# A change to a kernel

A Trainium2 kernel in raw Bass. Each change is traced through the code before it is run; then its result is given, and at the end why.

## The inputs

From the reference program:

~~~python
kernel_name = 'mk_adaln_d1_jaxref_r2_8aa7f7'
_drawn_inputs = setup_inputs
def setup_inputs(seed: int=0):
    np.random.seed(seed)
    _w = jnp.asarray
    def _L0_attn_setup():
        import jax, jax.numpy as jnp
        import numpy as np
        B, S, E, H = (2, 1024, 1024, 16)
        D = E // H
        key = jax.random.key(seed)
        ks = jax.random.split(key, 5)
        scale = 0.02
        return {'x': jax.random.normal(ks[0], (B, S, E), dtype=jnp.float32), 'Wq': jax.random.normal(ks[1], (E, E), dtype=jnp.float32) * scale, 'Wk': jax.random.normal(ks[2], (E, E), dtype=jnp.float32) * scale, 'Wv': jax.random.normal(ks[3], (E, E), dtype=jnp.float32) * scale, 'Wo': jax.random.normal(ks[4], (E, E), dtype=jnp.float32) * scale, 'bo': jnp.zeros((E,), dtype=jnp.float32)}
    _L0_attn_in = _L0_attn_setup()
    def _L0_ffn_setup():
        import jax, jax.numpy as jnp
        import numpy as np
        K = 2
        SCALING = 16.0 / 16.0
        key = jax.random.key(seed)
        ks = jax.random.split(key, 7)
        B, T, D, O, E, R = (2, 2048, 1024, 1024, 8, 16)
        return {'x': jax.random.normal(ks[0], (B, T, D), dtype=jnp.float32), 'W': jax.random.normal(ks[1], (O, D), dtype=jnp.float32) * (1.0 / np.sqrt(D)), 'b': jax.random.normal(ks[2], (O,), dtype=jnp.float32) * 0.02, 'lora_A': jax.random.normal(ks[3], (E, R, D), dtype=jnp.float32) * (1.0 / np.sqrt(D)), 'lora_B': jax.random.normal(ks[4], (E, O, R), dtype=jnp.float32) * 0.02, 'gate_w': jax.random.normal(ks[5], (E, D), dtype=jnp.float32) * 0.02, 'gate_b': jax.random.normal(ks[6], (E,), dtype=jnp.float32) * 0.02}
    _L0_ffn_in = _L0_ffn_setup()
    _L0_c = _w((lambda *s: np.random.randn(*s).astype(np.float32) * 0.05)(4, 1024))
    _L0_wmod = _w((lambda *s: np.random.randn(*s).astype(np.float32) * 0.05)(1024, 6 * 1024) * 1024 ** (-0.5))
    _d = {'L0_attn_x': _L0_attn_in['x'], 'L0_attn_Wq': _L0_attn_in['Wq'], 'L0_attn_Wk': _L0_attn_in['Wk'], 'L0_attn_Wv': _L0_attn_in['Wv'], 'L0_attn_Wo': _L0_attn_in['Wo'], 'L0_attn_bo': _L0_attn_in['bo'], 'L0_ffn_W': _L0_ffn_in['W'], 'L0_ffn_b': _L0_ffn_in['b'], 'L0_ffn_lora_A': _L0_ffn_in['lora_A'], 'L0_ffn_lora_B': _L0_ffn_in['lora_B'], 'L0_ffn_gate_w': _L0_ffn_in['gate_w'], 'L0_ffn_gate_b': _L0_ffn_in['gate_b'], 'L0_c': _L0_c, 'L0_wmod': _L0_wmod}
    _x0 = _d['L0_attn_x']
    _d['L0_attn_x'] = jax.random.normal(jax.random.fold_in(jax.random.key(seed), 1), (4, 1024, 1024), dtype=_x0.dtype)
    del _x0
    return _d
def setup_inputs(seed=0):
    import zlib
    import numpy as np
    out = dict(_drawn_inputs(seed))
    spreads = {'L0_attn_bo': (0.0, 1.046)}
    factors = {'L0_attn_Wq': 8.0,
     'L0_attn_Wk': 8.0,
     'L0_attn_Wv': 5.798,
     'L0_attn_Wo': 5.807,
     'L0_ffn_b': 37.982,
     'L0_ffn_lora_A': 4.06,
     'L0_ffn_lora_B': 4.047,
     'L0_ffn_gate_w': 4.643,
     'L0_ffn_gate_b': 43.445}
    for name, (base, spread) in spreads.items():
        noise = np.random.default_rng([zlib.crc32(name.encode()), seed]).standard_normal(out[name].shape)
        drawn = base * np.exp(spread * noise) if base else spread * noise
        out[name] = jnp.asarray(drawn.astype(out[name].dtype))
    for name, factor in factors.items():
        out[name] = (out[name] * factor).astype(out[name].dtype)
    return out
~~~

## The kernel

This version passes the check below. Parts that the changes do not touch are left out, as marked.

~~~python
from contextlib import ExitStack
import concourse.bass as bass
from concourse import mybir
F32 = mybir.dt.float32
F32R = mybir.dt.float32r
BF16 = mybir.dt.bfloat16
I32 = mybir.dt.int32
U32 = mybir.dt.uint32
ALU = mybir.AluOpType
ACT = mybir.ActivationFunctionType
AX = mybir.AxisListType
P = 128
B, S, E = 4, 1024, 1024
H = 16
D = E // H
KT = E // P
TT = S // P
PAIRS = H // 2
NE, R = 8, 16
NAG = NE * R + NE
HALF = 512
EPS = 1e-5
QSCALE = D ** -0.5
MASKED = -3.0e38
RSQRT_MAGIC = 0x5F3759DF
NEWTON = 4
EARLY, LATE = (0, 1, 3, 4), (2, 5)
UNITS = 2 * TT
def unit_chunks(u):
    t = u % TT
    return [(k0, min(4, t + 1 - k0)) for k0 in range(0, t + 1, 4)]
CHUNK0 = [sum(len(unit_chunks(v)) for v in range(u)) for u in range(UNITS + 1)]
CHUNKS = CHUNK0[UNITS]
GROUPS = UNITS // 2
ZUNITS = 6
ZMM = KT * 3
SLOTS = UNITS + 3
LN_CHUNKS = 2 * KT
STAT_CHUNKS = 2 * TT
LATE_W = 2 * P
LATE_N = len(LATE) * E // LATE_W
LATE_RING = 4
LATE_SPLIT = {slot: n for n, slot in enumerate((3, 4, 5, 6, 8, 9, 11, 12))}
LATE_MM = {slot + 2: n for slot, n in LATE_SPLIT.items()}
WO_PLAN = {slot: k for k, slot in enumerate((7, 10, 13, 14, 15, 16, 17, 18))}
LN_FIRST, LN_END = 7, 15
PLAIN = [(0,(8,8,8)),(3,(8,8,8)),(6,(8,8,8)),(9,(7,7,10)),(12,(7,8,9)),(15,(9,8,7))]
ALONE = [(SLOTS + i, (24,)) for i in range(ZUNITS)]
AFTER_NORM = [(15, (12, 12)), (17, (12, 12))] + [(SLOTS + i, (24,)) for i in range(4)]
def parts_of(plan, slot):
    return [(unit, sum(counts[:slot - first]), sum(counts[:slot - first + 1]))
            for unit, (first, counts) in enumerate(plan) if 0 <= slot - first < len(counts)]
def second_bank(plan, unit):
    return plan[unit][0] >= SLOTS and unit % 2 == 0
def slots_of(plan):
    return max(SLOTS, plan[-1][0] + len(plan[-1][1]))
def slot_of(plan, unit):
    return plan[unit][0] + len(plan[unit][1]) - 1
assert all(sum(counts) == ZMM for plan in (PLAIN, ALONE, AFTER_NORM) for _, counts in plan)
def norm_statistics(eng, step, tiles, st, dm, mean, rstd, v, half_v, t):
    sums = mean
    spread = sums.rearrange("p (t o) -> p t o", o=1).broadcast_to([P, tiles, 4])
    step(eng.tensor_reduce(sums, st[:, :, :, 1], AX.X, ALU.add))
    step(eng.scalar_tensor_tensor(out=dm, in0=spread, scalar=0.25, in1=st[:, :, :, 1],
                                  op0=ALU.mult, op1=ALU.subtract))
    eng.tensor_scalar(mean, sums, 0.25, None, ALU.mult)
    step(eng.tensor_tensor(dm, dm, dm, ALU.mult))
# ... lines 68 to 73 left out
    for _ in range(NEWTON):
        if tiles == 1:
            step(eng.scalar_tensor_tensor(out=t, in0=rstd, scalar=half_v, in1=rstd, op0=ALU.mult, op1=ALU.mult))
        else:
            step(eng.tensor_tensor(t, rstd, rstd, ALU.mult))
            step(eng.tensor_tensor(t, t, half_v, ALU.mult))
        step(eng.scalar_tensor_tensor(out=rstd, in0=t, scalar=1.5, in1=rstd, op0=ALU.subtract, op1=ALU.mult))
def stat_steps(tiles):
    return 8 + (2 if tiles == 1 else 3) * NEWTON
def modulate(pe, out, c_split, w_hi, w_lo):
    for k in range(KT):
        pe.matmul(out, c_split[:, k, :], w_hi[:, k, :], start=k == 0, stop=False)
        last = pe.matmul(out, c_split[:, k, :], w_lo[:, k, :], start=False, stop=k == KT - 1)
    return last
def sum_transposed(pe, out, rows, select):
    for tile in range(rows.shape[1] // P):
        last = pe.matmul(out[:, tile, :], rows[:, tile * P:(tile + 1) * P], select, start=True, stop=True)
    return last
def modulation_weights(wmod, vector, part, width):
    c0 = vector * E + part * width
    return wmod[:, c0:c0 + width].rearrange("(k p) n -> p k n", p=P)
def modulation_phase(nc, x, cT, wmod, c_split, select, mod_cols, identf, xn, ring_at):
    CH = 2 * len(EARLY)
    RING = 4
    with ExitStack() as ctx:
        def sb(name, shape, dt=F32):
            return ctx.enter_context(nc.sbuf_tensor(name, shape, dt))
        def sem(name):
            return ctx.enter_context(nc.semaphore(name))
# ... lines 103 to 111 left out
        psR = ctx.enter_context(nc.psum_tensor("psR", [P, 2, HALF], F32))
        psM = ctx.enter_context(nc.psum_tensor("psM", [P, len(EARLY), KT, B], F32))
# ... lines 114 to 124 left out
        def _(sp):
            sp.dma_start(c_in[:, :, :], cT).then_inc(c_loaded, 16)
            for half in range(2):
                sp.dma_start(xn[:, 4 * half:4 * half + 4, :],
                             x.rearrange("b (t p) e -> b p t e", p=P)[0][:, 4 * half:4 * half + 4, :]
                             ).then_inc(x_loaded[half], 16)
            for n in range(CH):
                if n >= RING:
                    sp.wait_ge(chunk_done, n - RING + 1)
                sp.dma_start(w_in[:, n % RING, :, :], modulation_weights(wmod, EARLY[n // 2], n % 2, HALF)
                             ).then_inc(w_loaded[n % RING], 16)
        def split_lo(eng, n):
            eng.wait_ge(w_hi_done, n + 1)
            eng.tensor_tensor(out=w_lo[:, n % RING, :, :], in0=w_in[:, n % RING, :, :],
                              in1=w_hi[:, n % RING, :, :].bitcast(F32), op=ALU.subtract).then_inc(w_lo_done[n % 2], 1)
        @block.gpsimd
        def _(pool):
            pool.memset(identf[:, :], 0.0).then_inc(ident_zeroed, 1)
            pool.wait_ge(ident_zeroed, 1)
            pool.affine_select(out=identf[:, :], in_=identf[:, :], compare_op=ALU.not_equal, fill=1.0,
                               base=0, pattern=[[-1, P]], channel_multiplier=1).then_inc(ident_ready, 1)
            pool.wait_ge(ident_ready, 1)
            pool.tensor_tensor(out=select[:, 0:B], in0=identf[0:2 * B, 0:B], in1=identf[0:2 * B, B:2 * B], op=ALU.add
                               ).then_inc(select_ready, 1)
            for n in range(0, CH, 2):
                split_lo(pool, n)
# ... lines 151 to 182 left out
        def _(dve):
            chain = [0]
            def step(ins):
                chain[0] += 1
                ins.then_inc(dve_chain, 1)
                dve.wait_ge(dve_chain, chain[0])
# ... lines 189 to 205 left out
            for t in range(TT):
                dve.tensor_scalar(xn[:, t, :], xn[:, t, :], mean[:, t:t + 1], rstd[:, t:t + 1],
                                  ALU.subtract, ALU.mult).then_inc(all_written, 1)
            for n in range(1, CH, 2):
                split_lo(dve, n)
# ... lines 211 to 215 left out
def attention_phase(nc, x, wqkv, wmod, c_split, select, mod_cols, identf, gate_rows, ctxT, wo, Wo, wo_at, arena_at, xn, nb=B):
    with ExitStack() as ctx:
        def sb(name, shape, dt=F32):
            return ctx.enter_context(nc.sbuf_tensor(name, shape, dt))
        def sem(name):
            return ctx.enter_context(nc.semaphore(name))
        BYTES = 4 * 2 * S
# ... lines 223 to 233 left out
        W = [sb("W_hi", [P, 3, KT, P], F32R), sb("W_lo", [P, 3, KT, P], F32R)]
# ... lines 235 to 238 left out
        PT = [[sb(f"PT_{part}{g}", [P, 6 + 2 * g, 2 * P], F32R) for part in ("hi", "lo")] for g in range(2)]
# ... lines 240 to 256 left out
        def psum(name, shape):
            return ctx.enter_context(nc.psum_tensor(name, shape, F32))
# ... lines 259 to 284 left out
        def wait_norm_lo(eng, b, n):
            if isinstance(b, int):
                eng.wait_ge(ln0_lo[0], (n + 1) // 2)
                if n > 1:
                    eng.wait_ge(ln0_lo[1], n // 2)
            else:
                eng.wait_ge(lnlo_done, b * LN_CHUNKS + (n - LN_CHUNKS))
        def val(hk, per, n):
            h, k = hk
            return h * (2 * per) + (k * per + max(n, 0))
        def nxt(hk):
            return (hk[0], hk[1] + 1)
        def prev(hk):
            return (hk[0], hk[1] - 1)
# ... lines 299 to 301 left out
            def batch(b, last):
                with eng.Fori(0, 3) as c:
                    h = eng.snap(4 * b + c)
                    step((h, 0), (h, 1), 2 * c + 2, True)
                    step((h, 1), (h, 2), 2 * c + 3, True)
                h = 4 * b + 3
                step((h, 0), (h, 1), 0, not last, stats=None if last else b + 1)
                if last:
                    step((h, 1), None, None, False)
                else:
                    step((h, 1), (4 * b + 4, 0), 1, True, norm=b + 1)
# ... lines 313 to 318 left out
        def _(sp):
            def load_w(hk, pair, part):
                n = 3 * hk[1] + part
                if not (isinstance(hk[0], int) and val(hk, 3, part) < 2):
                    sp.wait_ge(w_ready, val(hk, 3, part - 1) if part else val(prev(hk), 3, 2))
                sp.dma_start(W_in[:, n % 2, :, :], wqkv[bass.ds(pair, 1), part, :, :, :] if not isinstance(pair, int)
                             else wqkv[pair:pair + 1, part, :, :, :]).then_inc(w_in[n % 2], 16)
            def load_x(b):
                xt = x.rearrange("b (t p) e -> b p t e", p=P)
                sp.wait_ge(ctx_done, b * (PAIRS * GROUPS) - GROUPS)
                for half in range(2):
                    sp.dma_start(xn[:, 4 * half:4 * half + 4, :],
                                 xt[bass.ds(b, 1)].rearrange("o p t e -> (o p) t e")[:, 4 * half:4 * half + 4, :]
                                 ).then_inc(x_in[half], 16)
            def load_wo(k):
                sp.dma_start(Wo_in[:, k:k + 2, :], wo[:, k:k + 2, :]).then_inc(wo_in[k // 2], 16)
# ... lines 335 to 373 left out
        def late_split_lo(eng, n):
            eng.wait_ge(late_hi, n + 1)
            i = n % LATE_RING
            eng.tensor_tensor(out=l_lo[i][:, :, :], in0=l_in[i][:, :, :], in1=l_hi[i][:, :, :].bitcast(F32),
                              op=ALU.subtract).then_inc(late_lo[n % 2], 1)
        def norm_lo(eng, b, n, bufs, signal):
            half, k = n // KT, n % KT
            c = slice(half * HALF, (half + 1) * HALF)
            eng.wait_ge(lnhi_done, b * LN_CHUNKS + n + 1)
            eng.tensor_tensor(out=hT[1][:, k, c], in0=bufs[n % len(bufs)][:, :], in1=hT[0][:, k, c].bitcast(F32),
                              op=ALU.subtract).then_inc(signal, 1)
        @block.gpsimd
        def _(pool):
# ... lines 387 to 394 left out
            def split_w(hk, part):
                n = 3 * hk[1] + part
                pool.wait_ge(w_in[n % 2], hk[0] * 48 + 16 * (n // 2 + 1))
                if not (isinstance(hk[0], int) and hk == (0, 0)):
                    pool.wait_ge(z_done, val(prev(hk), ZUNITS, 2 * part + 2))
                pool.tensor_tensor(out=W[0][:, part, :, :], in0=W_in[:, n % 2, :, :],
                                   in1=one[:, 0:1].rearrange("p (a b) -> p a b", a=1).broadcast_to([P, KT, P]),
                                   op=ALU.mult).then_inc(whi_done, 1)
                pool.wait_ge(whi_done, val(hk, 3, part + 1))
                pool.tensor_tensor(out=W[1][:, part, :, :], in0=W_in[:, n % 2, :, :],
                                   in1=W[0][:, part, :, :].bitcast(F32), op=ALU.subtract).then_inc(w_ready, 1)
            def layer_norm(b):
                split_w((0, 0), 0)
                for n in range(0, LN_CHUNKS, 2):
                    norm_lo(pool, b, n, hn0, ln0_lo[0])
                split_w((0, 0), 1)
                split_w((0, 0), 2)
            def step(att, proj, wnext, prefetch, stats=None, norm=None):
# ... lines 413 to 418 left out
                if proj is None:
                    for j in range(SLOTS):
                        if j in LATE_SPLIT and LATE_SPLIT[j] % 2 == 0:
                            late_split_lo(pool, LATE_SPLIT[j])
                        if j in WO_PLAN:
                            k = WO_PLAN[j]
                            pool.wait_ge(wo_hi, k + 1)
                            pool.tensor_tensor(out=Wo_lo[:, k, :], in0=Wo_in[:, k, :],
                                               in1=Wo_hi[:, k, :].bitcast(F32), op=ALU.subtract).then_inc(wo_lo, 1)
                    pool.wait_ge(wo_lo, KT)
            run(pool, layer_norm, step)
# ... lines 430 to 450 left out
            def transposes(att, u):
                pe.wait_ge(norm_done, val(att, UNITS, u + 1))
                for n, (k0, nk) in enumerate(unit_chunks(u), CHUNK0[u]):
                    if n >= 2:
                        pe.wait_ge(ptlo_done, val(att, CHUNKS, n - 1))
                    for i in range(nk):
                        last = pe.transpose(psT[n % 2][:, i * P:(i + 1) * P],
                                            Pb[:, u % 2, (k0 + i) * P:(k0 + i + 1) * P], identf[:, :])
                    last.then_inc(tp_done, 1)
# ... lines 460 to 490 left out
            def v_transposes(proj, half, ctx_seen):
                pe.wait_ge(zs_done, val(proj, ZUNITS, 5 + half))
                if ctx_seen is not None:
                    pe.wait_ge(ctx_done, ctx_seen)
                pe.wait_ge(vlo_done, val(proj, 2, half))
                for i in range(4):
                    last = pe.transpose(psPV[:, i * P:(i + 1) * P], Zs[:, i * P:(i + 1) * P], identf[:, :])
                last.then_inc(vt_done, 1)
            def norm_chunk(b, n, banks):
                half, k = n // KT, n % KT
                if n % KT == 0 and not isinstance(b, int):
                    pe.wait_ge(xnorm_done, b * TT + (4 * half + 4 - TT))
                if not isinstance(b, int) or b * LN_CHUNKS + n + 1 > len(banks):
                    pe.wait_ge(lnaff_done, b * LN_CHUNKS + n - len(banks) + 1)
                for i in range(4):
                    last = pe.transpose(banks[n % len(banks)][:, i * P:(i + 1) * P],
                                        xn[:, 4 * half + i, k * P:(k + 1) * P], identf[:, :])
                last.then_inc(lnt_done, 1)
            def layer_norm(b):
                for n in range(LN_CHUNKS):
                    norm_chunk(b, n, psT)
# ... lines 512 to 542 left out
            def late_products(n):
                if n == 0:
                    pe.wait_ge(zs_done, ZUNITS * nb * PAIRS)
                else:
                    pe.wait_ge(late_rows, n)
                pe.wait_ge(late_lo[n % 2], n // 2 + 1)
                i = n % LATE_RING
                modulate(pe, psZ[0:2 * B, 0:LATE_W], c_split, l_hi[i], l_lo[i]).then_inc(late_done, 1)
            def late_columns(n):
                pe.wait_ge(late_rows, n + 1)
                tiles = LATE_W // P
                sum_transposed(pe, late_gates[:, n * tiles:(n + 1) * tiles, :], g_mod[:, :], select[:, 0:B]
                               ).then_inc(late_cols, 1)
# ... lines 556 to 561 left out
        def _(act):
            def pt_hi(att, u):
                g = u // 2
                hi = PT[g % 2][0]
                for n, (k0, nk) in enumerate(unit_chunks(u), CHUNK0[u]):
                    act.wait_ge(tp_done, val(att, CHUNKS, n + 1))
                    if g >= 2:
                        act.wait_ge(pv_done, val(att, GROUPS, g - 1))
                    q = (u % 2) * P
                    act.activation(hi[:, k0:k0 + nk, q:q + P],
                                   psT[n % 2][:, 0:nk * P].rearrange("p (k q) -> p k q", q=P), ACT.Copy
                                   ).then_inc(pthi_done, 1)
            def exps(att, u):
                n = (u % TT + 1) * P
                act.wait_ge(max_done, val(att, UNITS, u + 1))
                if u >= 2:
                    act.wait_ge(tp_done, val(att, CHUNKS, CHUNK0[u - 1]))
                act.activation(Pb[:, u % 2, 0:n], psS[u % 2][:, 0:n], ACT.Exp, bias=negmax[:, u:u + 1],
                               accum_out=rowsum[:, u:u + 1]).then_inc(exp_done, 1)
            def context_lo(att, g):
                act.wait_ge(pv_done, val(att, GROUPS, g + 1))
                if g:
                    act.wait_ge(ctx_done, val(att, GROUPS, g))
                act.activation(ctx_lo[:, :], psPV[D:P, 0:2 * P], ACT.Copy).then_inc(ctxlo_done, 1)
            def copy_z(proj, unit, norm, plan):
                act.wait_ge(z_done, val(proj, ZUNITS, unit + 1))
                if unit == 0:
                    act.wait_ge(vt_done, val(proj, 2, 0))
                    if norm is not None:
                        wait_norm_lo(act, norm, LN_CHUNKS)
                elif unit == 5:
                    act.wait_ge(vt_done, val(proj, 2, 1))
                else:
                    act.wait_ge(qklo_done, val(proj, 8, 2 * unit))
                act.activation(Zs[:, :], (psT[0] if second_bank(plan, unit) else psZ)[:, :], ACT.Copy).then_inc(zs_done, 1)
            def qk_hi(proj, unit):
                par, c = proj[1] % 2, slice((unit % 2) * HALF, (unit % 2 + 1) * HALF)
                dst = (Qs if unit < 2 else Ks)[par]
                act.wait_ge(zs_done, val(proj, ZUNITS, unit + 1))
                for head in range(2):
                    rows = slice(head * D, (head + 1) * D)
                    act.activation(dst[rows, head, c], Zs[rows, :], ACT.Copy, scale=QSCALE if unit < 2 else 1.0
                                   ).then_inc(qkhi_done, 1)
            def v_hi(proj, half):
                act.wait_ge(vt_done, val(proj, 2, half + 1))
                act.activation(Vs[proj[1] % 2][:, :, 4 * half:4 * half + 4, 0:D],
                               psPV[:, :].rearrange("p (t h d) -> p h t d", h=2, d=D), ACT.Copy
                               ).then_inc(vhi_done, 1)
            def norm_affine(b, n, banks, bufs):
                k = n % KT
                act.wait_ge(lnt_done, b * LN_CHUNKS + n + 1)
                if n >= len(bufs):
                    wait_norm_lo(act, b, n + 1 - len(bufs))
                act.activation(bufs[n % len(bufs)][:, :], banks[n % len(banks)][:, :], ACT.Identity,
                               bias=modb[:, 0, k:k + 1], scale=modb[:, 1, k:k + 1]).then_inc(lnaff_done, 1)
            def layer_norm(b):
                act.wait_ge(modb_done, b + 1)
                for n in range(LN_CHUNKS):
                    norm_affine(b, n, psT, hn0)
            def load_chunk(b, n):
                if n:
                    act.wait_ge(xc_used, b * STAT_CHUNKS + n - STAT_CHUNKS)
                src = x.rearrange("b (t p) e -> b t p e", p=P)
                src = src[b:b + 1] if isinstance(b, int) else src[bass.ds(b, 1)]
                act.dma_start(hn[1][:, :], src[:, n // 2, :, (n % 2) * HALF:(n % 2 + 1) * HALF]
                              .rearrange("o p e -> (o p) e")).then_inc(xc_in, 16)
# ... lines 628 to 677 left out
        def _(dve):
            def row_max(att, u):
                dve.wait_ge(scores_done, val(att, UNITS, u + 1))
                dve.tensor_reduce(negmax[:, u:u + 1], psS[u % 2][:, 0:(u % TT + 1) * P], AX.X, ALU.max,
                                  negate=True).then_inc(max_done, 1)
            def invert(att, u):
                dve.wait_ge(exp_done, val(att, UNITS, u + 1))
                dve.reciprocal(rinv[:, u:u + 1], rowsum[:, u:u + 1]).then_inc(rinv_done, 1)
            def normalize(att, u):
                n = (u % TT + 1) * P
                dve.wait_ge(rinv_done, val(att, UNITS, u + 1))
                dve.tensor_scalar(Pb[:, u % 2, 0:n], Pb[:, u % 2, 0:n], rinv[:, u:u + 1], None, ALU.mult
                                  ).then_inc(norm_done, 1)
            def pt_lo(att, u):
                hi, lo = PT[(u // 2) % 2]
                for n, (k0, nk) in enumerate(unit_chunks(u), CHUNK0[u]):
                    dve.wait_ge(pthi_done, val(att, CHUNKS, n + 1))
                    q = (u % 2) * P
                    dve.tensor_tensor(lo[:, k0:k0 + nk, q:q + P],
                                      psT[n % 2][:, 0:nk * P].rearrange("p (k q) -> p k q", q=P),
                                      hi[:, k0:k0 + nk, q:q + P].bitcast(F32), ALU.subtract
                                      ).then_inc(ptlo_done, 1)
            def context_sum(att, g):
                head, gg = g // 4, g % 4
                dve.wait_ge(ctxlo_done, val(att, GROUPS, g + 1))
                if g == 0:
                    dve.wait_ge(ctx_out, val(att, 16, 16))
                dve.tensor_tensor(ctxs[head * D:(head + 1) * D, gg * 2 * P:(gg + 1) * 2 * P],
                                  psPV[0:D, 0:2 * P], ctx_lo[:, :], ALU.add).then_inc(ctx_done, 1)
# ... lines 707 to 720 left out
            def v_lo(proj, half):
                v = Vs[proj[1] % 2][:, :, 4 * half:4 * half + 4, :]
                dve.wait_ge(vhi_done, val(proj, 2, half + 1))
                dve.tensor_tensor(v[:, :, :, D:2 * D], psPV[:, :].rearrange("p (t h d) -> p h t d", h=2, d=D),
                                  v[:, :, :, 0:D].bitcast(F32), ALU.subtract).then_inc(vlo_done, 1)
            def norm_chain(b):
                count = [0]
                def chain(ins):
                    count[0] += 1
                    ins.then_inc(st_done, 1)
                    dve.wait_ge(st_done, b * stat_steps(TT) + (count[0] - stat_steps(TT)))
                return chain
            def piece_statistics(b, n):
                dve.wait_ge(xc_in, b * (16 * STAT_CHUNKS) + 16 * (n + 1 - STAT_CHUNKS))
                ins = dve.bn_stats(st[:, n // 2, 2 * (n % 2):2 * (n % 2) + 2, :].rearrange("p a c -> p (a c)"),
                                   hn[1][:, :])
                ins.then_inc(xc_used, 1)
            def statistics(b, chain):
                norm_statistics(dve, chain, TT, st[:, :, :, :], dm[:, :, :], mean[:, :], rstd[:, :],
                                var[:, :], hvar[:, :], rtmp[:, :])
            def columns(b):
                bs = slice(b, b + 1) if isinstance(b, int) else bass.ds(b, 1)
                dve.tensor_copy(modb[:, :, :], mod_cols[:, 0:2, :, bs].rearrange("p v k o -> p v (k o)")
                                ).then_inc(modb_done, 1)
            def normalize_x(b, t):
                if t % 4 == 0:
                    dve.wait_ge(x_in[t // 4], b * 16)
                dve.tensor_scalar(xn[:, t, :], xn[:, t, :], mean[:, t:t + 1], rstd[:, t:t + 1],
                                  ALU.subtract, ALU.mult).then_inc(xnorm_done, 1)
            def norm_hi(b, n, bufs):
                half, k = n // KT, n % KT
                dve.wait_ge(lnaff_done, b * LN_CHUNKS + n + 1)
                dve.tensor_copy(hT[0][:, k, half * HALF:(half + 1) * HALF],
                                bufs[n % len(bufs)][:, :]).then_inc(lnhi_done, 1)
            def layer_norm(b):
                columns(b)
                for n in range(LN_CHUNKS):
                    norm_hi(b, n, hn0)
                    if n % 2:
                        norm_lo(dve, b, n, hn0, ln0_lo[1])
# ... lines 761 to 813 left out
            dve.scalar_tensor_tensor(out=g_abs[:, :, :, :], in0=g_sign[:, :, :, :], scalar=1.0, in1=g_abs[:, :, :, :],
                                     op0=ALU.subtract, op1=ALU.mult).then_inc(gate_chain, 1)
def feed_forward_phase(nc, x, ctxT, gate_rows, mod_cols, identf, Wo, w, lb, bo, bw, gate_b, out, nb=B):
    tiles = nb * TT
    with ExitStack() as ctx:
        def sb(name, shape, dt=F32):
            return ctx.enter_context(nc.sbuf_tensor(name, shape, dt))
        def sem(name):
            return ctx.enter_context(nc.semaphore(name))
        def split_pair(name, shape):
            hi = sb(name + "_hi", shape, F32R)
            at = nc.sbuf_base
            sb(name + "_bytes", shape)
            lo = nc.alloc_sbuf_tensor_at(name + "_lo", shape, F32R, offset=at)
            return hi, lo, nc.alloc_sbuf_tensor_at(name + "_in", shape, F32, offset=at)
        Wo_hi, Wo_lo, _ = Wo
        Ww_hi, Ww_lo, Ww_in = split_pair("Ww", [P, KT, E + NAG])
        LB_hi, LB_lo, LB_in = split_pair("LB", [P, E])
        ctx_in = sb("ctx_in", [P, 2, KT, P])
        c_hi, c_lo = sb("c_hi", [P, KT, P], F32R), sb("c_lo", [P, KT, P], F32R)
# ... lines 834 to 841 left out
        xaT_hi, xaT_lo = sb("xaT_hi", [P, P], F32R), sb("xaT_lo", [P, P], F32R)
        iota_i, iota = sb("iota_i", [P, NE], I32), sb("iota", [P, NE])
        logits, top, topi, topf = sb("logits", [P, NE]), sb("top", [P, 8]), sb("topi", [P, 8], U32), sb("topf", [P, 8])
        first, gates = sb("first", [P, NE]), sb("gates", [P, NE])
# ... lines 846 to 849 left out
        def psum(name, shape):
            return ctx.enter_context(nc.psum_tensor(name, shape, F32))
# ... lines 852 to 854 left out
        FC = [(0, 388), (388, 776), (776, E + NAG)]
        psA = psF[:, 2 * HALF + E - FC[2][0]:2 * HALF + FC[2][1] - FC[2][0]]
        ww_in = [sem(f"ww_in{i}") for i in range(4)]
        lb_in, rows_in = sem("lb_in"), sem("rows_in")
        ww_hi, ww_ready = sem("ww_hi"), sem("ww_ready")
        iota_done, iota_ready = sem("iota_done"), sem("iota_ready")
        c_in, x_in = [sem("c_in0"), sem("c_in1")], [sem("xt_in0"), sem("xt_in1")]
        out_done = [sem("out_done0"), sem("out_done1")]
        ga_in, gb_in = sem("ga_in"), sem("gb_in")
        chi_done, clo_done, o_done, po_free, x1_done = (
            sem("chi_done"), sem("clo_done"), sem("o_done"), sem("po_free"), sem("x1_done"))
        x1_chain, xn_done, xt_done, aff_done, h2hi_done, h2lo_done, modb_done = (
            sem("x1_chain"), sem("xn2_done"), sem("xt_done"), sem("aff_done"), sem("h2hi_done"),
# ... lines 868 to 875 left out
        def val(t, per, n):
            m, k = t
            return m * (2 * per) + (k * per + n)
        def uses(t, per=16):
            m, k = t
            return m * per + (k // 2 + 1) * per
        def add(t, n):
            return (t[0], t[1] + n)
        def number(t):
            return t[0] * 2 + t[1]
        def run(eng, head, body, tail):
            head()
            def batch(b, last):
                with eng.Fori(0, 3) as c:
                    m = eng.snap(4 * b + c)
                    body((m, 0), b, b)
                    body((m, 1), b, b)
                m = 4 * b + 3
                body((m, 0), b, b)
                if last:
                    tail((m, 1), b)
                else:
                    body((m, 1), b, b + 1)
            if nb > 1:
                with eng.Fori(0, nb - 1) as b:
                    batch(b, False)
            batch(nb - 1, True)
        def weight_lo(eng, k):
            eng.wait_ge(ww_hi, k + 1)
            eng.tensor_tensor(out=Ww_lo[:, k, :], in0=Ww_in[:, k, :], in1=Ww_hi[:, k, :].bitcast(F32),
                              op=ALU.subtract).then_inc(ww_ready, 1)
        def new_batch(t, b, b2):
            return b2 is not b
        @block.sync
        def _(sp):
            xf = x.rearrange("b (t p) e -> (b t) p e", p=P)
            of = out.rearrange("b (t p) e -> (b t) p e", p=P)
            def load_ctx(t, b, tile):
                c = ctxT.rearrange("(b k) p t -> b p k t", k=KT)
                c = c[b] if isinstance(b, int) else c[bass.ds(b, 1)].rearrange("o p k t -> (o p) k t")
                src = c[:, :, tile * P:(tile + 1) * P] if isinstance(tile, int) else c[:, :, bass.ds(tile * P, P)]
                sp.dma_start(ctx_in[:, t[1] % 2, :, :], src).then_inc(c_in[t[1] % 2], 16)
            def load_x(t):
                n = number(t)
                src = xf[n] if isinstance(n, int) else xf[bass.ds(n, 1)].rearrange("o p e -> (o p) e")
                sp.dma_start(xt[:, t[1] % 2, :], src).then_inc(x_in[t[1] % 2], 16)
            def load_gate(b, which, dst, s):
                src = gate_rows[which, :, b:b + 1, :] if isinstance(b, int) else gate_rows[which, :, bass.ds(b, 1), :]
                sp.dma_start(dst[:, :].rearrange("p (t e) -> p t e", e=P),
                             src.rearrange("t o p -> o t p").broadcast_to([P, KT, P])).then_inc(s, 16)
            load_ctx((0, 0), 0, 0)
            for i in range(2):
                sp.dma_start(Ww_in[:, 2 * i:2 * i + 2, :], w[:, 2 * i:2 * i + 2, :]).then_inc(ww_in[i], 16)
            for dst, src in ((bo_b, bo), (bw_b, bw)):
                sp.dma_start(dst[:, :], src.broadcast_to([P, E])).then_inc(rows_in, 16)
            sp.dma_start(gate_bb[:, :], gate_b.broadcast_to([P, NE])).then_inc(rows_in, 16)
            load_x((0, 0))
            load_gate(0, 0, ga, ga_in)
            load_gate(0, 1, gb, gb_in)
            for i in range(2, 4):
                sp.dma_start(Ww_in[:, 2 * i:2 * i + 2, :], w[:, 2 * i:2 * i + 2, :]).then_inc(ww_in[i], 16)
            sp.dma_start(LB_in[:, :], lb).then_inc(lb_in, 16)
            load_ctx((0, 1), 0, 1)
            load_x((0, 1))
            def store(t):
                sp.wait_ge(y_done, val(t, 1, 2))
                n = number(t)
                dst = of[n] if isinstance(n, int) else of[bass.ds(n, 1)].rearrange("o p e -> (o p) e")
                sp.dma_start(dst, xt[:, t[1] % 2, :]).then_inc(out_done[t[1] % 2], 16)
            def body(t, b, b2, ahead=None):
                b3, tile = ahead
                if b3 is not None:
                    sp.wait_ge(clo_done, val(t, 1, 1))
                    load_ctx(add(t, 2), b3, tile)
                if ahead_gate(t, b, b2, ahead):
                    sp.wait_ge(x1_done, val(t, 1, 1))
                    load_gate(b + 1, 0, ga, ga_in)
                store(t)
                if new_batch(t, b, b2):
                    sp.wait_ge(yb_done, val(t, 1, 1))
                    load_gate(b2, 1, gb, gb_in)
                if b3 is not None:
                    sp.wait_ge(out_done[t[1] % 2], uses(t))
                    load_x(add(t, 2))
            def ahead_gate(t, b, b2, ahead):
                return new_batch(t, b, b2)
            def batch(b, last):
                with sp.Fori(0, 3) as c:
                    m = sp.snap(4 * b + c)
                    body((m, 0), b, b, (b, 2 * c + 2))
                    body((m, 1), b, b, (b, 2 * c + 3))
                m = 4 * b + 3
                body((m, 0), b, b, (None, 0) if last else (b + 1, 0))
                if last:
                    store((m, 1))
                else:
                    body((m, 1), b, b + 1, (b + 1, 1))
            if nb > 1:
                with sp.Fori(0, nb - 1) as b:
                    batch(b, False)
            batch(nb - 1, True)
            for par in range(2):
                sp.wait_ge(out_done[par], 16 * (tiles // 2))
        @block.gpsimd
        def _(pool):
            pool.iota(iota_i[:, :], pattern=[[1, NE]], base=0, channel_multiplier=0).then_inc(iota_done, 1)
            def context_lo(t):
                pool.wait_ge(chi_done, val(t, 1, 1))
                pool.tensor_tensor(out=c_lo[:, :, :], in0=ctx_in[:, t[1] % 2, :, :],
                                   in1=c_hi[:, :, :].bitcast(F32), op=ALU.subtract).then_inc(clo_done, 1)
            def residual(t):
                pool.wait_ge(yb_done, val(t, 1, 1))
                pool.tensor_tensor(out=xt[:, t[1] % 2, :], in0=xt[:, t[1] % 2, :], in1=yb[:, :], op=ALU.add
                                   ).then_inc(y_done, 1)
            def head():
                context_lo((0, 0))
                for k in range(1, KT, 2):
                    weight_lo(pool, k)
                context_lo((0, 1))
            def body(t, b, b2):
                if not (isinstance(t[0], int) and number(t) + 2 >= tiles):
                    context_lo(add(t, 2))
                residual(t)
            pool.memset(yb[:, :], 0.0).then_inc(y_done, 1)
            run(pool, head, body, lambda t, b: residual(t))
        @block.tensor
        def _(pe):
            def output_projection(t, ks, first, last_k):
                if first:
                    pe.wait_ge(clo_done, val(t, 1, 1))
                    if not (isinstance(t[0], int) and number(t) == 0):
                        pe.wait_ge(po_free, val(t, 1, 0))
                for k in ks:
                    for a, wv in ((c_hi, Wo_hi), (c_hi, Wo_lo), (c_lo, Wo_hi)):
                        for half in range(2):
                            c = slice(half * HALF, (half + 1) * HALF)
                            last = pe.matmul(psO[:, c], a[:, k, :], wv[:, k, c],
                                             start=k == 0 and a is c_hi and wv is Wo_hi,
                                             stop=k == KT - 1 and a is c_lo)
                if last_k:
                    last.then_inc(o_done, 1)
            def norm_transposes(t):
                pe.wait_ge(xn_done, val(t, 1, 1))
                for k in range(KT):
                    last = pe.transpose(psH[:, k // 4, k % 4, :], xn2[:, k * P:(k + 1) * P], identf[:, :])
                    if k % 4 == 3:
                        last.then_inc(xt_done, 1)
            def feed_forward(t):
                pe.wait_ge(ww_ready, KT + 1)
                pe.wait_ge(h2lo_done, val(t, 1, 1))
                def base(g, k):
                    c0, c1 = FC[g]
                    o = psF[:, g * HALF:g * HALF + c1 - c0]
                    pe.matmul(o, h2_hi[:, k, :], Ww_hi[:, k, c0:c1], start=k == 0, stop=False)
                    pe.matmul(o, h2_hi[:, k, :], Ww_lo[:, k, c0:c1], start=False, stop=False)
                    return pe.matmul(o, h2_lo[:, k, :], Ww_hi[:, k, c0:c1], start=False,
                                     stop=g == 2 and k == KT - 1)
# ... lines 1033 to 1043 left out
                for g in range(3):
# ... lines 1045 to 1047 left out
                    pe.matmul(o, xaT_hi[:, :], LB_lo[:, c0:c1], start=False, stop=False)
                    last = pe.matmul(o, xaT_lo[:, :], LB_hi[:, c0:c1], start=False, stop=True)
                last.then_inc(f_done, 1)
            def head():
                output_projection((0, 0), range(KT), True, True)
            def body(t, b, b2):
                output_projection(add(t, 1), range(2), True, False)
                norm_transposes(t)
                output_projection(add(t, 1), range(2, KT), False, True)
                feed_forward(t)
            def tail(t, b):
                norm_transposes(t)
                feed_forward(t)
            run(pe, head, body, tail)
        @block.scalar
        def _(act):
            def context_hi(t):
                act.wait_ge(c_in[t[1] % 2], uses(t))
                act.wait_ge(o_done, val(t, 1, 0))
                act.activation(c_hi[:, :, :], ctx_in[:, t[1] % 2, :, :], ACT.Copy).then_inc(chi_done, 1)
            def norm_hi(t):
                act.wait_ge(modb_done, val(t, 1, 1))
                for k in range(KT):
                    if k % 4 == 0:
                        act.wait_ge(xt_done, val(t, 2, k // 4 + 1))
                    last = act.activation(h2n[:, k, :], psH[:, k // 4, k % 4, :], ACT.Identity,
                                          bias=modb[:, 0, k:k + 1], scale=modb[:, 1, k:k + 1])
                    if k % 4 == 3:
                        last.then_inc(aff_done, 1)
                act.wait_ge(aff_done, val(t, 2, 2))
                act.activation(h2_hi[:, :, :], h2n[:, :, :], ACT.Copy).then_inc(h2hi_done, 1)
            def gate_exp(t):
                act.wait_ge(gap_done, val(t, 1, 1))
                act.activation(e2[:, :], gap[:, :], ACT.Exp).then_inc(e2_done, 1)
            def xa_hi(t):
                act.wait_ge(xat_done, val(t, 1, 1))
                act.activation(xaT_hi[:, :], psX[:, 0:P], ACT.Copy).then_inc(xathi_done, 1)
            def head():
                context_hi((0, 0))
                for k in range(KT):
                    act.wait_ge(ww_in[k // 2], 16)
                    act.activation(Ww_hi[:, k, :], Ww_in[:, k, :], ACT.Copy).then_inc(ww_hi, 1)
                act.wait_ge(lb_in, 16)
                act.activation(LB_hi[:, :], LB_in[:, :], ACT.Copy).then_inc(ww_hi, 1)
                context_hi((0, 1))
            def body(t, b, b2):
                norm_hi(t)
                if not (isinstance(t[0], int) and number(t) + 2 >= tiles):
                    context_hi(add(t, 2))
                gate_exp(t)
                xa_hi(t)
            def tail(t, b):
                norm_hi(t)
                gate_exp(t)
                xa_hi(t)
            run(act, head, body, tail)
        @block.vector
        def _(dve):
            X_STEPS = 1 + stat_steps(1)
            G_STEPS = 10
            def norm_chain(t, before=0):
                count = [before]
                def chain(ins):
                    count[0] += 1
                    ins.then_inc(x1_chain, 1)
                    dve.wait_ge(x1_chain, val(t, X_STEPS, count[0]))
                return chain
            def residual(t, b, starts):
                chain = norm_chain(t)
                bs = slice(b, b + 1) if isinstance(b, int) else bass.ds(b, 1)
                dve.tensor_copy(modb[:, :, :], mod_cols[:, 2:4, :, bs].rearrange("p v k o -> p v (k o)")
                                ).then_inc(modb_done, 1)
                dve.wait_ge(o_done, val(t, 1, 1))
                if starts:
                    dve.wait_ge(ga_in, b * 16 + 16)
                dve.tensor_tensor(xn2[:, :], psO[:, :], bo_b[:, :], ALU.add).then_inc(po_free, 1)
                dve.wait_ge(po_free, val(t, 1, 1))
                chain(dve.tensor_tensor(xn2[:, :], xn2[:, :], ga[:, :], ALU.mult))
                dve.wait_ge(x_in[t[1] % 2], uses(t))
                x1 = xt[:, t[1] % 2, :]
                dve.tensor_tensor(x1, x1, xn2[:, :], ALU.add).then_inc(x1_done, 1)
                dve.wait_ge(x1_done, val(t, 1, 1))
                for half in range(2):
                    last = dve.bn_stats(st[:, 0, 2 * half:2 * half + 2, :].rearrange("p a c -> p (a c)"),
                                        x1[:, half * HALF:(half + 1) * HALF])
                last.then_inc(bn_done, 1)
            def statistics(t):
                chain = norm_chain(t, 1)
                dve.wait_ge(bn_done, val(t, 1, 1))
                norm_statistics(dve, chain, 1, st[:, :, :, :], dm[:, :, :], mean[:, :], rstd[:, :],
                                var[:, :], hvar[:, :], rtmp[:, :])
            def normalize(t):
                dve.tensor_scalar(xn2[:, :], xt[:, t[1] % 2, :], mean[:, 0:1], rstd[:, 0:1],
                                  ALU.subtract, ALU.mult).then_inc(xn_done, 1)
            def gating(t):
                count = [0]
                def chain(ins):
                    count[0] += 1
                    ins.then_inc(gate_chain, 1)
                    dve.wait_ge(gate_chain, val(t, G_STEPS, count[0]))
# ... lines 1148 to 1150 left out
                chain(dve.max(out=top[:, :], in_=logits[:, :]))
                dve.tensor_tensor(gap[:, :], top[:, 1:2], top[:, 0:1], ALU.subtract).then_inc(gap_done, 1)
                chain(dve.max_index(out=topi[:, :], in_max=top[:, :], in_values=logits[:, :]))
                chain(dve.tensor_copy(topf[:, :], topi[:, :]))
# ... lines 1155 to 1157 left out
                chain(dve.tensor_tensor(g2[:, :], e2[:, :], g1[:, :], ALU.mult))
                chain(dve.tensor_scalar(first[:, :], iota[:, :], topf[:, 0:1], g1[:, :], ALU.is_equal, ALU.mult))
                chain(dve.tensor_scalar(gates[:, :], iota[:, :], topf[:, 1:2], g2[:, :], ALU.is_equal, ALU.mult))
                chain(dve.tensor_tensor(gates[:, :], gates[:, :], first[:, :], ALU.add))
                assert count[0] == G_STEPS
# ... lines 1163 to 1167 left out
            def xa_lo(t):
                dve.wait_ge(xathi_done, val(t, 1, 1))
                dve.tensor_tensor(xaT_lo[:, :], psX[:, 0:P], xaT_hi[:, :].bitcast(F32), ALU.subtract
                                  ).then_inc(xatlo_done, 1)
            def output(t, b, starts):
                dve.wait_ge(f_done, val(t, 1, 1))
                dve.wait_ge(y_done, val(t, 1, 1))
                w2, c2 = FC[0][1], FC[2][0]
                dve.tensor_tensor(yb[:, 0:c2].rearrange("p (g c) -> p g c", c=w2),
                                  psF[:, 0:2 * HALF].rearrange("p (g c) -> p g c", c=HALF)[:, :, 0:w2],
                                  bw_b[:, 0:c2].rearrange("p (g c) -> p g c", c=w2), ALU.add)
                dve.tensor_tensor(yb[:, c2:E], psX[:, 0:E - c2], bw_b[:, c2:E], ALU.add).then_inc(px_free, 1)
                dve.wait_ge(px_free, val(t, 1, 1))
                dve.tensor_tensor(yb[:, c2:E], yb[:, c2:E], psF[:, 2 * HALF:2 * HALF + E - c2], ALU.add
                                  ).then_inc(pf_free, 1)
                if starts:
                    dve.wait_ge(gb_in, b * 16 + 16)
                dve.wait_ge(pf_free, val(t, 1, 1))
                dve.tensor_tensor(yb[:, :], yb[:, :], gb[:, :], ALU.mult).then_inc(yb_done, 1)
            def norm_lo(t):
                dve.wait_ge(h2hi_done, val(t, 1, 1))
                dve.tensor_tensor(h2_lo[:, :, :], h2n[:, :, :], h2_hi[:, :, :].bitcast(F32), ALU.subtract
                                  ).then_inc(h2lo_done, 1)
            def head():
                for k in range(0, KT, 2):
                    weight_lo(dve, k)
                dve.wait_ge(ww_hi, KT + 1)
                dve.tensor_tensor(LB_lo[:, :], LB_in[:, :], LB_hi[:, :].bitcast(F32), ALU.subtract
                                  ).then_inc(ww_ready, 1)
                dve.wait_ge(iota_done, 1)
                dve.tensor_copy(iota[:, :], iota_i[:, :]).then_inc(iota_ready, 1)
                dve.wait_ge(iota_ready, 1)
                dve.wait_ge(rows_in, 48)
                residual((0, 0), 0, True)
                statistics((0, 0))
                normalize((0, 0))
            def body(t, b, b2):
                norm_lo(t)
                residual(add(t, 1), b2, new_batch(t, b, b2))
                gating(t)
                statistics(add(t, 1))
                normalize(add(t, 1))
                xa_lo(t)
                output(t, b, True)
            def tail(t, b):
                norm_lo(t)
                gating(t)
                xa_lo(t)
                output(t, b, True)
            run(dve, head, body, tail)
def program(nc, x, cT, wmod, wqkv, wo, w, lb, bo, bw, gate_b, out, nb=B):
    gate_rows = nc.dram_tensor("gate_rows", [2, KT, B, P], F32, kind="Internal").ap()
    ctxT = nc.dram_tensor("ctxT", [nb * PAIRS, P, S], F32, kind="Internal").ap()
    with ExitStack() as ctx:
        identf = ctx.enter_context(nc.sbuf_tensor("identf", [P, P], F32))
        mod_cols = ctx.enter_context(nc.sbuf_tensor("mod_cols", [P, 4, KT, B], F32))
        wo_at = nc.sbuf_base
        ctx.enter_context(nc.sbuf_tensor("Wo_bytes", [P, 2, KT, E], F32))
# ... lines 1226 to 1228 left out
        with nc.sbuf_tensor("pair_arena", [P, 2 * 4 * 2 * S], F32), \
                nc.sbuf_tensor("c_split", [P, KT, 2 * B], F32R) as c_split, \
                nc.sbuf_tensor("select", [2 * B, 2 * B], F32) as select:
# ... lines 1232 to 1236 left out
def kernel(L0_attn_x, L0_attn_Wq, L0_attn_Wk, L0_attn_Wv, L0_attn_Wo, L0_attn_bo, L0_ffn_W, L0_ffn_b,
# ... lines 1238 to 1241 left out
    def features_by_partition(a):
        return np.ascontiguousarray(a.T.reshape(KT, P, a.shape[0]).transpose(1, 0, 2))
    def by_pair(a):
        return a.T.reshape(KT, P, PAIRS, P).transpose(2, 1, 0, 3)
# ... lines 1246 to 1259 left out
    args = [nc.dram_tensor(f"in_{n}", a.shape, F32, kind="ExternalInput").ap() for n, a in arrays.items()]
    out = nc.dram_tensor("out", (B, S, E), F32, kind="ExternalOutput").ap()
# ... lines 1262 to 1265 left out
~~~

## The check

Each version is built for the chip and then run in the instruction-level simulator with its race detector on. The run must end, and the outputs must be finite and agree with the reference within bounds. A version can fail by a data race, a semaphore race, a deadlock, NaN or inf, wrong values, a read of memory that it has not written, or a refusal by the build. The simulator fills memory that was never written with NaN and refuses most reads of bytes that still belong to an earlier tile.

## Change 1, to the kernel above

~~~diff
--- before.py
+++ after.py
@@ -40,9 +40,9 @@
 LATE_W = 2 * P
 LATE_N = len(LATE) * E // LATE_W
 LATE_RING = 4
-LATE_SPLIT = {slot: n for n, slot in enumerate((3, 4, 5, 6, 8, 9, 11, 12))}
+LATE_SPLIT = {slot: n for n, slot in enumerate((5, 6, 7, 8, 10, 11, 12, 13))}
 LATE_MM = {slot + 2: n for slot, n in LATE_SPLIT.items()}
-WO_PLAN = {slot: k for k, slot in enumerate((7, 10, 13, 14, 15, 16, 17, 18))}
+WO_PLAN = {slot: k for k, slot in enumerate((9, 12, 14, 15, 16, 16.5, 17, 18))}
 LN_FIRST, LN_END = 7, 15
 PLAIN = [(0,(8,8,8)),(3,(8,8,8)),(6,(8,8,8)),(9,(7,7,10)),(12,(7,8,9)),(15,(9,8,7))]
 ALONE = [(SLOTS + i, (24,)) for i in range(ZUNITS)]
~~~

### Trace

1. The diff has one hunk, with two changed lines.
 - `LATE_SPLIT` moves its eight slots from (3, 4, 5, 6, 8, 9, 11, 12) to (5, 6, 7, 8, 10, 11, 12, 13). `LATE_MM`, derived as `slot + 2`, moves from 5, 6, 7, 8, 10, 11, 13, 14 to 7, 8, 9, 10, 12, 13, 14, 15. Touched: `l_in`, `l_hi`, `l_lo`, `g_mod`, `psZ`, and semaphores `late_in`, `late_hi`, `late_lo`, `late_done`, `late_rows`, `late_cols`.
 - `WO_PLAN` moves its slots from (7, 10, 13, 14, 15, 16, 17, 18) to (9, 12, 14, 15, 16, 16.5, 17, 18). Touched: `Wo_in`, `Wo_hi`, `Wo_lo`, and semaphores `wo_in`, `wo_hi`, `wo_lo`.
 - No shape or allocation changes, so there is no space to add up.

2. Late chunks on Pool. `for j in range(SLOTS)` runs with SLOTS = UNITS + 3 = 16 + 3 = 19, so j = 0..18. `if j in LATE_SPLIT and LATE_SPLIT[j] % 2 == 0` fires at j = 5 (n = 0), 7 (n = 2), 10 (n = 4) and 12 (n = 6). These are four even chunks, as before. Each waits `late_hi >= n + 1` and raises `late_lo[0]`, which ends at 4. The largest value that `late_products` needs there is n // 2 + 1 = 4, at n = 6. All of the new keys are integers below 19, so none is lost.

3. Late products: does any fall off the end? The keys of `LATE_MM` run to 15, inside range(19). Each product still comes two slots after its split, and chunk order 0..7 is kept. `late_products(n)` waits `late_rows >= n` for n > 0 and `late_lo[n % 2] >= n // 2 + 1`, so reuse of `psZ` and the reads of `l_lo[n % 4]` are held by semaphores and not by slots. The ring's refill wait and the row evacuation are in lines left out. On the printed lines nothing here fails.

4. The Wo split on Pool, key by key. The mapping built by `enumerate` is 9→0, 12→1, 14→2, 15→3, 16→4, 16.5→5, 17→6, 18→7. The test is `if j in WO_PLAN`, with j an integer from `range(SLOTS)`. A dict lookup of 16 or 17 does not match the key 16.5. Is k = 5 then reached by this loop? The body runs at j = 9, 12, 14, 15, 16, 17, 18, with k = 0, 1, 2, 3, 4, 6, 7. That is seven trips, and k = 5 is never issued.

5. Count of `wo_lo`. Each trip ends in `.then_inc(wo_lo, 1)`, so the loop gives 7. After it stands `pool.wait_ge(wo_lo, KT)` with KT = E // P = 8. In the earlier version the keys 7, 10, 13..18 are all integers below 19, and the same loop gives 8, which agrees with the constant. Now the wait wants 8 and can meet 7. This printed loop is the only printed increment of `wo_lo`.

6. Does the loop even reach that wait? Trip k waits `wo_hi >= k + 1`. At j = 17, k = 6 wants 7; at j = 18, k = 7 wants 8. The writer of `Wo_hi` is in lines left out. If it walks the same slots, it makes seven increments: Pool's k = 6 passes only once the copy for k = 7 has landed, and Pool's k = 7 then waits for an eighth that does not come. If that writer instead makes all eight, Pool passes both and stops at `wait_ge(wo_lo, 8)` with 7. Either way Pool stops inside the last attention step.

7. Could a wrong value or an unwritten read come first? `Wo_lo[:, 5, :]` is left without its low part, and `output_projection` would read it through `wv[:, k, c]`. However, this read belongs to the feed-forward phase, where it first needs `clo_done`. That is raised by Pool's `context_lo`, which comes after Pool's blocked wait in Pool's own stream. So the tensor engine does not reach the missing slice before the stall.

8. Shared slots. Slot 12 now holds both a late split (n = 6) and a Wo split (k = 1); on Pool the two run one after the other in the printed order. They write `l_lo[2]` and `Wo_lo[:, 1, :]`, each behind its own wait. The order on the other engines is in lines left out; the printed part shows no fault.

9. Weighing: the late chunk shift closes on its semaphores as far as printed. The key 16.5 certainly drops k = 5 from Pool's integer loop, on every schedule, and the final count of 8 is unreachable. The forecast is a hang on Pool in the last step, either at `wo_hi >= 8` or at `wo_lo >= 8`, ahead of any use of the unwritten slice.

Verdict before the run: it deadlocks (chance of passing: 2 in 100).

### Result

The version deadlocked.

~~~text
DeadlockException: Deadlock detected!
simulate(): machine quiescent with 6 timeline(s) still parked — deadlock:
  The program has branches, so an instruction said to be still to come may never run.
  Core 0: PL is stuck at I-1175 (TensorTensor, kernel.py:426): wo_hi (Sem171) is 7 and must be >= 8. Everything found on this core that adds to it has run; ACT I-8482 (Activation, kernel.py:673) is the last in program order.
  Core 0: SP is stuck at I-10953 (EventSemaphore, just before kernel.py:917): barrier_Pool_Activation_PE_DVE_SP_release (Sem97) is 0 and must be >= 1. PL I-10956 (EventSemaphore, just before kernel.py:981) would add 4, but comes 4 instructions after I-1175, where PL is stuck; 1 more instruction would add to it.
  Core 0: ACT is stuck at I-10947 (EventSemaphore, just before kernel.py:1067): barrier_Pool_Activation_PE_DVE_SP_release (Sem97) is 0 and must be >= 1. PL I-10956 (EventSemaphore, just before kernel.py:981) would add 4, but comes 4 instructions after I-1175, where PL is stuck; 1 more instruction would add to it.
  Core 0: PE is stuck at I-10949 (EventSemaphore, just before kernel.py:1012): barrier_Pool_Activation_PE_DVE_SP_release (Sem97) is 0 and must be >= 1. PL I-10956 (EventSemaphore, just before kernel.py:981) would add 4, but comes 4 instructions after I-1175, where PL is stuck; 1 more instruction would add to it.
  ... the rest is left out
~~~

## Trying a fix

Steps 4 to 6 found this fault. `16.5` in `WO_PLAN` matches no integer slot. The message settles step 6's alternative: ACT's increments of `wo_hi` end at 7, and Pool's k = 7 at line 426 needs 8. Eight distinct integer keys are required; `LATE_SPLIT` already has eight.

~~~diff
--- before.py
+++ after.py
@@ -43,5 +43,5 @@
 LATE_SPLIT = {slot: n for n, slot in enumerate((5, 6, 7, 8, 10, 11, 12, 13))}
 LATE_MM = {slot + 2: n for slot, n in LATE_SPLIT.items()}
-WO_PLAN = {slot: k for k, slot in enumerate((9, 12, 14, 15, 16, 16.5, 17, 18))}
+WO_PLAN = {slot: k for k, slot in enumerate((9, 12, 13, 14, 15, 16, 17, 18))}
 LN_FIRST, LN_END = 7, 15
 PLAIN = [(0,(8,8,8)),(3,(8,8,8)),(6,(8,8,8)),(9,(7,7,10)),(12,(7,8,9)),(15,(9,8,7))]
~~~

The keys are eight distinct integers below 19, so Pool's loop gives `wo_lo` 8 and the copies should give `wo_hi` 8. From k = 2 on the slots equal those of the passing version, and the later starts of k = 0 and 1 stay. New is slot 13, shared by Wo chunk 2 and odd late chunk 7, whose order on left-out lines is unseen. Slot 12 was already shared, and ACT reached the barrier, so this risk looks small. Chance of passing: 91 in 100.

The patched version passed the check.

The run confirms that eight integer slots let the last step finish and that slot 13 can hold both splits in the simulator; the patched version was not run on a chip. It cures the fault. The late shift and the later slots of k = 0 and 1 stay. What it gives up is the move of k = 2, 3 and 4 to slots 14, 15 and 16, and the move of k = 5 off slot 16. The `LATE_SPLIT` change was not tested alone.

## Why change 1 failed

The deciding rule comes from the code: a dictionary key that the loop variable never equals drops its trip, and a wait for at least a count cannot be met by fewer increments. Before the change, eight integer slots below 19 protected the loop.

The Trainium skill's page on debugging hangs names unsatisfiable semaphore waits as a usual cause of hangs, so a chip would be expected to hang too.

The trace in hindsight. The forecast was right, and steps 4 and 6 decided it. Step 5's 7 for `wo_lo` is what the full loop would give. Pool stalls before the increment for k = 7, so at the stall `wo_lo` stands at 6 and `wait_ge(wo_lo, KT)` is not reached. Step 6 rested on the left-out writer of `wo_hi` and kept two cases open; the final count of 7 in the message fits only the first. That the writer on ACT looks up the same integer slots is inferred from that count, since its lines are not printed. Step 7's claim that the feed-forward read does not come first fits the message, which parks PE at the barrier. Steps 3 and 8 left the order on the other engines open; the patched version, which keeps the late shift and the shared slot 12, passed and showed no fault there.

To carry over. When a schedule's slot numbers are edited, check that every key is a value the consuming loop takes, here an integer in `range(SLOTS)`, and count the trips against the final waits such as `wo_hi >= k + 1`.
